# A change to a kernel

A Trainium2 kernel in Tile for eight cores. Each change is traced through the code before it is run; then its result is given, and at the end why.

## The inputs

From the reference program:

~~~python
kernel_name = 'mk_metaformer_d1_conv_nchw96_cbf418'
~~~

The reference program's inputs, by name, type and shape, before any split over the cores:

~~~text
x: bfloat16 [4, 96, 256, 256]
L0_conv_Wv: bfloat16 [96, 96]
L0_conv_bv: bfloat16 [96]
L0_conv_Wqk: bfloat16 [192, 96]
L0_conv_bqk: bfloat16 [192]
L0_conv_Wm1: bfloat16 [2, 256]
L0_conv_bm1: bfloat16 [256]
L0_conv_Wm2: bfloat16 [256, 3]
L0_conv_bm2: bfloat16 [3]
L0_conv_Wdw: bfloat16 [96, 1, 5, 5]
L0_conv_bdw: bfloat16 [96]
L0_conv_Wp: bfloat16 [96, 96]
L0_conv_bp: bfloat16 [96]
L0_ffn_W1: bfloat16 [384, 96]
L0_ffn_b1: bfloat16 [384]
L0_ffn_W2: bfloat16 [96, 384]
L0_ffn_b2: bfloat16 [96]
~~~

## The kernel

This version passes the check below. Parts that the changes do not touch are left out, as marked.

~~~python
import numpy as np
import concourse.bass as bass
from concourse import mybir
from concourse.replica_groups import get_cc_xor_peer_info
BF = mybir.dt.bfloat16
F16 = mybir.dt.float16
F32 = mybir.dt.float32
I16 = mybir.dt.int16
ALU = mybir.AluOpType
ACT = mybir.ActivationFunctionType
AX = mybir.AxisListType
C = 96
HID = 384
NB = 16
T = 2048
SCALE = 32.0 ** -0.5
CHUNKS = [(s,) for s in range(16)]
EARLY = {"x", "sqa", "rb", "vc", "q", "k", "vt", "P", "am", "av", "ar", "at", "rf", "rbf", "Rb"}
MAGIC = 1.5 * 2.0 ** 31
def input_shard_spec():
    return {"x": (("core_a", "core_b"), None, None, None)}
def _consts():
# ... lines 23 to 25 left out
    rel = np.stack([np.repeat(v, 15), np.tile(v, 15)]).astype(np.float32)
# ... lines 27 to 38 left out
def kernel(tc, ins, outs):
# ... lines 40 to 53 left out
    with es:
        cp = es.enter_context(tc.tile_pool(name="consts", bufs=1))
        pp = es.enter_context(tc.tile_pool(name="psum", bufs=1, space=bass.MemoryType.PSUM))
        dp = es.enter_context(tc.tile_pool(name="dram", bufs=1, space=bass.MemoryType.DRAM))
        def W(shape, dt, tag, bufs=1):
            return (wpb if tag in EARLY else pools["late"]).tile(shape, dt, name=tag, tag=tag, bufs=bufs)
        def PS(tag="mm", bufs=3, shape=(128, 512), dt=F32):
            return pp.tile(list(shape), dt, name=tag, tag=tag, bufs=bufs)
        ident = cp.tile([128, 128], BF, name="ident")
        idf16 = cp.tile([128, 128], F16, name="idf16")
        sel = cp.tile([128, 16, 32], BF, name="sel")
        flag = cp.tile([128, 1], F32, name="flag")
        nflag = cp.tile([128, 1], F32, name="nflag")
        ones = cp.tile([128, 1], BF, name="ones")
        pools = {}
        wpb = es.enter_context(tc.tile_pool(name="early", bufs=1))
        def load_rows(dst, i0, n):
            xi = x[0]
            if i0 + n <= 126:
                nc.sync.dma_start(dst, xi[:, bass.ds(hh * 128 + (2 + i0), n), :])
            elif i0 >= 126:
                nc.sync.dma_start(dst, xi[:, bass.ds(hh * (-128) + (128 + i0 - 126), n), :])
            else:
                k = 126 - i0
                load_rows(dst[:, 0:k], i0, k)
                load_rows(dst[:, k:n], 126, n - k)
# ... lines 80 to 83 left out
        stage_pool = tc.tile_pool(name="stage", bufs=1)
        sp = stage_pool.__enter__()
        idst = sp.tile([128, 128], F32, name="idst")
# ... lines 87 to 93 left out
        for nm, key, bkey, r0 in (("q", "L0_conv_Wqk", "L0_conv_bqk", 0), ("k", "L0_conv_Wqk", "L0_conv_bqk", 96), ("v", "L0_conv_Wv", "L0_conv_bv", 0)):
            raw = sp.tile([C, C], BF, name="raw" + nm)
            nc.sync.dma_start(raw[:], ins[key][r0:r0 + C, :])
            s = sp.tile([C, 1], F32, name="rs" + nm)
            nc.vector.tensor_reduce(s[:], raw[:], AX.X, ALU.add)
            nc.vector.tensor_scalar(s[:], s[:], -1.0 / C, None, op0=ALU.mult)
            cen = sp.tile([C, C], F16, name="cen" + nm)
# ... lines 101 to 103 left out
            w = cp.tile([128, C], F16, name="wT" + nm)
            nc.vector.memset(w[C:128, :], 0.0)
            nc.vector.tensor_copy(w[:C, :], ps[:])
            br = sp.tile([C + 1, C], BF, name="br" + nm)
# ... lines 108 to 110 left out
        rawp = sp.tile([C, C], BF, name="rawp")
# ... lines 112 to 114 left out
        wpT = cp.tile([128, C], BF, name="wpT")
        nc.vector.memset(wpT[C:128, :], 0.0)
        nc.vector.tensor_copy(wpT[:C, :], ps[:])
        bdw = sp.tile([C, 1], BF, name="bdw")
        nc.sync.dma_start(bdw[:], ins["L0_conv_bdw"][:].rearrange("(o a) -> o a", a=1))
        bpr = sp.tile([C, 1], BF, name="bpr")
# ... lines 121 to 123 left out
        cvec = cp.tile([C, 1], F32, name="cvec")
        nc.vector.tensor_tensor(cvec[:], ps[:], bpr[:], op=ALU.add)
        def q_mul_tile(dst_f16, src):
            nc.vector.tensor_copy(dst_f16, src)
            nc.vector.tensor_scalar(dst_f16.bitcast(I16), dst_f16.bitcast(I16), MAGIC, MAGIC, op0=ALU.add, op1=ALU.subtract)
        w1T = cp.tile([128, HID], F16, name="w1T")
        nc.vector.memset(w1T[C:128, :], 0.0)
        w2T = cp.tile([128, 3, C], F16, name="w2T")
        for i in range(3):
            r = sp.tile([128, C], BF, name="w1r%d" % i)
            nc.sync.dma_start(r[:], ins["L0_ffn_W1"][i * 128:(i + 1) * 128, :])
            rq = sp.tile([128, C], F16, name="w1q%d" % i)
# ... lines 136 to 139 left out
        r = sp.tile([C, HID], BF, name="w2r")
        nc.sync.dma_start(r[:], ins["L0_ffn_W2"][:, :])
        rq = sp.tile([C, HID], F16, name="w2q")
# ... lines 143 to 147 left out
        b1 = cp.tile([128, 3], F32, name="b1")
        b2 = cp.tile([C, 1], F32, name="b2")
        b1r = sp.tile([128, 3], BF, name="b1r")
        nc.sync.dma_start(b1r[:], ins["L0_ffn_b1"][:].rearrange("(i p) -> p i", p=128))
        b1h = sp.tile([128, 4], F16, name="b1h")
        nc.vector.tensor_copy(b1h[:, 0:3], b1r[:])
        b2r = sp.tile([C, 1], BF, name="b2r")
# ... lines 155 to 160 left out
        relt = sp.tile([2, 225], F32, name="relt")
        nc.sync.dma_start(relt[:], d_rel[:, :])
        wm1r = sp.tile([2, 256], BF, name="wm1r")
        nc.sync.dma_start(wm1r[:], ins["L0_conv_Wm1"][:, :])
        wm1 = sp.tile([2, 256], F32, name="wm1")
        nc.vector.tensor_copy(wm1[:], wm1r[:])
        bm1r = sp.tile([128, 2], BF, name="bm1r")
        nc.sync.dma_start(bm1r[:], ins["L0_conv_bm1"][:].rearrange("(i p) -> p i", p=128))
        bm1 = sp.tile([128, 2], F32, name="bm1")
        nc.vector.tensor_copy(bm1[:], bm1r[:])
        wm2r = sp.tile([128, 2, 3], BF, name="wm2r")
        nc.sync.dma_start(wm2r[:], ins["L0_conv_Wm2"][:, :].rearrange("(i p) h -> p i h", p=128))
        wm2 = sp.tile([128, 2, 3], F16, name="wm2")
        nc.vector.tensor_copy(wm2[:], wm2r[:])
        bm2r = sp.tile([128, 3], BF, name="bm2r")
        nc.sync.dma_start(bm2r[:], ins["L0_conv_bm2"][:].partition_broadcast(128))
        hid = sp.tile([128, 2, 15, 15], F32, name="hid")
        for i in range(2):
            ps = PS(shape=(128, 225))
            nc.tensor.matmul(ps[:], wm1[:, i * 128:(i + 1) * 128], relt[:], start=True, stop=True)
            nc.scalar.activation(hid[:, i].rearrange("p a b -> p (a b)"), ps[:], ACT.Relu, bias=bm1[:, i:i + 1])
        h8 = sp.tile([128, 2, 2, 8, 15, 8], F16, name="h8")
        for b0 in range(8):
            nc.vector.tensor_copy(h8[:, 0, :, b0], hid[:, :, :, b0:b0 + 8])
            nc.vector.tensor_tensor(h8[:, 1, :, b0], hid[:, :, :, b0:b0 + 8], h8[:, 0, :, b0], op=ALU.subtract)
        mc = sp.tile([128, 64], F32, name="mc")
        mr_ = sp.tile([128, 64], F32, name="mr_")
        nc.sync.dma_start(mc[:], d_samec[:, :])
        nc.sync.dma_start(mr_[:], d_diffr[:, :])
        BT = cp.tile([128, 4, 3, 64], F16, name="BT")
        def bias_table():
            psb = PS(shape=(64, 64, 3))
            for n in range(64):
                ny, nx = n // 8, n % 8
                for i in range(4):
                    nc.tensor.matmul(psb[:, n, :], h8[:, i // 2, i % 2, 7 - nx, 7 - ny:15 - ny, :].rearrange("p a b -> p (a b)"), wm2[:, i % 2, :], start=(i == 0), stop=(i == 3))
            bsum = sp.tile([128, 64, 3], F32, name="bsum")
            nc.vector.tensor_tensor(bsum[:64], psb[:], bm2r[:64].unsqueeze(1).to_broadcast([64, 64, 3]), op=ALU.add)
            psb = PS(shape=(128, 64, 3))
            nc.tensor.matmul(psb[64:128].rearrange("p n h -> p (n h)"), idst[:64, :64], bsum[:64].rearrange("p n h -> p (n h)"), start=True, stop=True)
            nc.vector.tensor_copy(bsum[64:128], psb[64:128])
            bh = sp.tile([128, 3, 64], F32, name="bh")
            bt3 = sp.tile([128, 3, 64], F32, name="bt3")
            rowf = sp.tile([128, 64], F32, name="rowf")
            nc.vector.tensor_scalar(rowf[:], mr_[:], flag[:, 0:1], None, op0=ALU.mult)
            nc.vector.tensor_scalar(rowf[:], rowf[:], -1.0, 1.0, op0=ALU.mult, op1=ALU.add)
            nc.vector.tensor_copy(bh[:], bsum[:].rearrange("p n h -> p h n"))
            b3 = [128, 3, 64]
            both = sp.tile([128, 64], F32, name="both")
            nc.vector.tensor_tensor(both[:], mc[:], rowf[:], op=ALU.mult)
            nc.vector.tensor_scalar(BT[:, 0], bh[:], 1.0 / SCALE, None, op0=ALU.mult)
            nc.vector.tensor_tensor(both[:], both[:], rowf[:], op=ALU.subtract)
            nc.vector.tensor_scalar(both[:], both[:], 100.0 / SCALE, None, op0=ALU.mult)
            nc.vector.tensor_scalar(mc[:], mc[:], 100.0 / SCALE, -100.0 / SCALE, op0=ALU.mult, op1=ALU.add)
            nc.vector.tensor_scalar(rowf[:], rowf[:], 100.0, -100.0, op0=ALU.mult, op1=ALU.add)
            nc.vector.tensor_tensor(bt3[:], bh[:], rowf[:].unsqueeze(1).to_broadcast(b3), op=ALU.add)
            nc.vector.tensor_scalar(BT[:, 2], bt3[:], 1.0 / SCALE, None, op0=ALU.mult)
            nc.vector.tensor_copy(BT[:, 1], mc[:].unsqueeze(1).to_broadcast(b3))
            nc.vector.tensor_copy(BT[:, 3], both[:].unsqueeze(1).to_broadcast(b3))
        sels = sp.tile([128, 16, 32], F32, name="sels")
        nc.sync.dma_start(sels[:].rearrange("p a b -> p (a b)"), d_sel[:, :])
        nc.vector.tensor_copy(sel[:], sels[:])
        wdr = sp.tile([C, 5, 5], BF, name="wdr")
        nc.sync.dma_start(wdr[:].rearrange("c a b -> c (a b)"), ins["L0_conv_Wdw"][:, 0, :, :].rearrange("c a b -> c (a b)"))
        Z = [dp.tile([C, 6, 20, 16, 2], BF, name="Zd%d" % i) for i in range(2)]
        def put_z(i, w):
            wi = sp.tile([C, 6, 20, 16, 2], BF, name="wi%d" % i)
            for pq in range(2):
                nc.vector.tensor_copy(wi[:, :, :, :, pq], w[:, pq:pq + 6])
            nc.sync.dma_start(Z[i][:].rearrange("c d r s q -> c (d r s q)"), wi[:].rearrange("c d r s q -> c (d r s q)"))
        wz = sp.tile([C, 7, 20, 16], BF, name="wz")
# ... lines 232 to 239 left out
        CW = cp.tile([128, 3, 32, 128], BF, name="CWt")
        def load_cw(zt, r0, r1, g0=0, g1=32):
            for c_ in range(3):
                for par in range(2):
                    p0 = c_ * 40 + par
                    for t in range(3):
                        d = 3 - 2 * (t - 1) - par
                        m0 = c_ * 32
                        src = zt[:, d, r0:r1].rearrange("(g c) r s q -> c r g (s q)", c=3)[c_]
                        nc.sync.dma_start(CW[p0 + 2 * r0:p0 + 2 * r1 - 1:2, t, g0:g1, m0:m0 + 32], src[:, g0:g1])
        def late_taps():
            wl = sp.tile([C, 7, 20, 16], BF, name="wl")
            nc.vector.tensor_copy(wl[:].rearrange("c d r s -> c (d r s)"), wz[:].rearrange("c d r s -> c (d r s)"))
            for (r, s) in ((14, 10), (14, 11), (15, 11), (12, 12), (13, 12), (13, 13)):
                nc.vector.tensor_scalar(wl[:, :, r, s], wl[:, :, r, s], nflag[:C, 0:1], None, op0=ALU.mult)
            wfl = sp.tile([C, 5, 5], F32, name="wfl")
            nc.vector.tensor_scalar(wfl[:], wdr[:], flag[:C, 0:1], None, op0=ALU.mult)
            for (r, s, dy) in ((12, 10, 4), (11, 11, 4), (12, 11, 3), (15, 12, 1), (16, 12, 0), (15, 13, 0)):
                for dx in range(5):
                    d = 5 - dx
                    nc.vector.tensor_tensor(wl[:, d, r, s:s + 1], wl[:, d, r, s:s + 1], wfl[:, dy, dx:dx + 1], op=ALU.add)
            put_z(1, wl)
            stage_pool.__exit__(None, None, None)
            pools["late"] = es.enter_context(tc.tile_pool(name="late", bufs=1, reuse_waits="tile"))
        Vd = dp.tile([C, 132, 2, 130], BF, name="Vd")
        CVd = [dp.tile([C, 16, 2, 128], BF, name="CVd%d" % u) for u in range(8)]
        r1d = [dp.tile([16, 128], F16, name="r1d%d" % s) for s in range(17)]
        r2d = [dp.tile([16, 128], F16, name="r2d%d" % s) for s in range(16)]
        Rd = [dp.tile([C, 64], BF, name="Rd%d" % s) for s in range(16)]
        chunk_of = {b: c for c, bs in enumerate(CHUNKS) for b in bs}
        mine = [nc.dram_tensor("mine%d" % c, [C, len(bs) * T], BF) for c, bs in enumerate(CHUNKS)]
        every = [nc.dram_tensor("every%d" % c, [8, C, len(bs) * T], BF) for c, bs in enumerate(CHUNKS)]
        mhalf = cp.tile([128, 16], F32, name="mhalf")
        nc.vector.memset(mhalf[:], -0.5)
        xs_t = [cp.tile([128, T], F16, name="xs%d" % i) for i in range(2)]
        ao_t = [cp.tile([128, 8, 256], BF, name="ao%d" % i) for i in range(5)]
        cv_t = [cp.tile([128, 8, 2, 128], BF, name="cv%d" % i) for i in range(1)]
        xe = cp.tile([128, 1024], F16, name="xe")
        tt_t = [cp.tile([128, T], F16, name="tt%d" % i) for i in range(2)]
        ci_t = cp.tile([128, 32, 130], BF, name="ci")
        for t_ in xs_t + [xe]:
            nc.gpsimd.memset(t_[C:128, :].bitcast(F32), 0.0)
            nc.gpsimd.memset(t_[C:C + 1, :], 1.0)
        def clear_pads():
            nc.gpsimd.memset(CW[:].rearrange("p a b c -> p (a b c)").bitcast(F32), 0.0)
            nc.gpsimd.memset(ci_t[96:128].rearrange("p a b -> p (a b)").bitcast(F32), 0.0)
            for t_ in ao_t:
                nc.gpsimd.memset(t_[C:128].rearrange("p a b -> p (a b)").bitcast(F32), 0.0)
            for t_ in cv_t:
                nc.gpsimd.memset(t_[C:128].rearrange("p a b c -> p (a b c)").bitcast(F32), 0.0)
            for t_ in tt_t:
                nc.gpsimd.memset(t_[C:128, :].bitcast(F32), 0.0)
        cen = cp.tile([C, C], F16, name="cen")
        nc.vector.tensor_scalar(cen[:], idf16[:C, :C], 1.0 / C, None, op0=ALU.subtract)
        def evac(e, o, i):
            if e == "v":
                nc.vector.tensor_copy(o, i)
            else:
                nc.scalar.activation(o, i, ACT.Copy)
        class Stats:
            def __init__(self, xt, sq, nch, eps, dtile, tag):
                self.__dict__.update(xt=xt, sq=sq, nch=nch, eps=eps, dt=dtile, tag=tag)
            def mm(self):
                self.st = st = PS(shape=(128, 2, self.nch))
                for c in range(self.nch):
                    sl = slice(c * 128, (c + 1) * 128)
                    nc.tensor.matmul(st[:, 0, c:c + 1], self.xt[:, sl], ones[:C, :], start=True, stop=True)
                    nc.tensor.matmul(st[:, 1, c:c + 1], self.sq[:, sl], ones[:C, :], start=True, stop=True)
            def small(self):
                nch, tag, st = self.nch, self.tag, self.st
                m = W([128, 16], F32, tag + "m", 2)
                v = W([128, 16], F32, tag + "v", 2)
                self.rr = rr = W([128, 32], F16, tag + "r", 2)
                nc.vector.tensor_scalar(m[:, :nch], st[:, 0, :], 1.0 / C, None, op0=ALU.mult)
                nc.vector.tensor_tensor(v[:, :nch], m[:, :nch], m[:, :nch], op=ALU.mult)
                nc.vector.scalar_tensor_tensor(v[:, :nch], st[:, 1, :], 1.0 / C, v[:, :nch], op0=ALU.mult, op1=ALU.subtract)
                nc.vector.tensor_scalar(v[:, :nch], v[:, :nch], 0.0, self.eps, op0=ALU.max, op1=ALU.add)
                nc.gpsimd.tensor_tensor(rr[:, :nch], v[:, :nch], mhalf[:, :nch], op=ALU.pow)
            def fin(self):
                k = self.nch
                tp = PS(shape=(32, 128), dt=F16)
                nc.tensor.transpose(tp[:k, :], self.rr[:, :k], idf16[:])
                ts = W([32, 128], F16, self.tag + "t", 2)
                nc.vector.tensor_copy(ts[:k, :], tp[:k, :])
                nc.sync.dma_start(self.dt[0:k, :], ts[:k, :])
        def vtile():
            vc = W([C, 2216], BF, "vc", 1)
            def view(o):
                return vc[:, o:o + 2080].rearrange("c (r q i) -> c r q i", q=2, i=130)
            return vc, view
        def v_store(vc, view, n, dst_rows):
            nc.gpsimd.tensor_copy(view(0)[:, :n, :, 1:3], view(129)[:, :n, :, 0:2])
            v = view(0)
            nc.gpsimd.tensor_copy(v[:, :n, 0, 0:1], v[:, :n, 0, 2:3])
            nc.gpsimd.tensor_copy(v[:, :n, 1, 0:1], v[:, :n, 1, 1:2])
            nc.gpsimd.tensor_copy(v[:, :n, 0, 129:130], v[:, :n, 0, 128:129])
            nc.gpsimd.tensor_copy(v[:, :n, 1, 129:130], v[:, :n, 1, 127:128])
            for (i0, k0, m) in dst_rows:
                nc.gpsimd.dma_start(Vd[:, i0:i0 + m].rearrange("c r q i -> c (r q i)"), vc[:, k0 * 260:(k0 + m) * 260])
        class Ln1:
            def __init__(self, loads, nrows, dtile, xs):
                self.n = nrows * 256
                self.dt, self.xs, self.nrows = dtile, xs, nrows
                if loads[0][1] - 2 in (0, 8):
                    self.xt = first_x[(loads[0][1] - 2) // 8]
                    return
                self.xt = W([C, T], BF, "x", 3)
                xv = self.xt[:, :self.n].rearrange("c (r w) -> c r w", w=256)
                for (k, i0, m) in loads:
                    load_rows(xv[:, k:k + m], i0, m)
            def square(self):
                sq = W([C, T], BF, "sqa", 1)
                nc.gpsimd.tensor_tensor(sq[:, :self.n], self.xt[:, :self.n], self.xt[:, :self.n], op=ALU.mult)
                self.st = Stats(self.xt, sq, self.n // 128, 1e-6, self.dt, "a")
            def fin(self):
                self.st.fin()
                self.rb = rb = W([C, T], F16, "rb", 2)
                nch = self.n // 128
                nc.sync.dma_start(rb[:, :self.n], self.dt[0:nch, :].rearrange("a b -> (a b)").partition_broadcast(C))
            def apply(self):
                n = self.n
                x3 = self.xt[:, :n].rearrange("c (r w) -> c r w", w=256)
                r3 = self.rb[:, :n].rearrange("c (r w) -> c r w", w=256)
                o3 = self.xs[:C, :n].rearrange("c (w r x) -> c r w x", w=32, x=8)
                def win(a):
                    return a[:, :, 4:252].rearrange("c r (w x) -> c r w x", x=8)
                nc.vector.tensor_tensor(o3[:, :, 0:31, :], win(x3), win(r3), op=ALU.mult)
                nc.vector.tensor_tensor(o3[:, :, 31, 0:4], x3[:, :, 252:256], r3[:, :, 252:256], op=ALU.mult)
                nc.vector.tensor_tensor(o3[:, :, 31, 4:8], x3[:, :, 0:4], r3[:, :, 0:4], op=ALU.mult)
        class Edge(Ln1):
            def __init__(self):
                Ln1.__init__(self, ((0, 0, 2), (2, 130, 2)), 4, r1d[16], xe)
            def v(self):
                vc, view = vtile()
                for k in range(2):
                    ps = PS(shape=(C, 512))
                    nc.tensor.matmul(ps[:].rearrange("c (r w x) -> c r w x", r=2, x=8), wT["v"][:], self.xs[:, 0:1024].rearrange("c (w r x) -> c r w x", w=32, x=8)[:, 2 * k:2 * k + 2], start=True, stop=True)
                    evac("a", view(3)[:, 2 * k:2 * k + 2, :, 0:128].rearrange("c r q i -> c r i q"), ps[:].rearrange("c (r i q) -> c r i q", r=2, q=2))
                v_store(vc, view, 4, ((0, 0, 2), (130, 2, 2)))
        class Band(Ln1):
            def __init__(self, s):
                self.s = s
                self.qkt = [None, None]
                Ln1.__init__(self, ((0, 2 + 8 * s, 8),), 8, r1d[s], xs_t[s % 2])
            def qk(self, hf):
                qk = self.qkt[hf] = {}
                for nm in ("q", "k"):
                    t_ = W([C, 1024], BF, nm, 2)
                    for e in range(2):
                        ps = PS(shape=(C, 512))
                        nc.tensor.matmul(ps[:], wT[nm][:], self.xs[:, hf * 1024 + e * 512:hf * 1024 + (e + 1) * 512], start=True, stop=True)
                        evac("a", t_[:, e * 512:(e + 1) * 512], ps[:])
                        yield
                    qk[nm] = t_
            def vpoly(self):
                xw = self.xs[:].rearrange("c (w r x) -> c r w x", w=32, x=8)
                vc, view = vtile()
                for k in range(4):
                    ps = PS(shape=(C, 512))
                    nc.tensor.matmul(ps[:].rearrange("c (r w x) -> c r w x", r=2, x=8), wT["v"][:], xw[:, 2 * k:2 * k + 2], start=True, stop=True)
                    evac("a", view(3)[:, 2 * k:2 * k + 2, :, 0:128].rearrange("c r q i -> c r i q"), ps[:].rearrange("c (r i q) -> c r i q", r=2, q=2))
                    yield
                v_store(vc, view, 8, ((2 + 8 * self.s, 0, 8),))
            def vtok(self):
                self.vt = vt = W([128, 16, C], BF, "vt", 2)
                for j0 in range(0, 16, 5):
                    nj = min(5, 16 - j0)
                    ps = PS(shape=(128, 5, C))
                    for j in range(nj):
                        nc.tensor.matmul(ps[:, j, :], self.xs[:, (j0 + j) * 128:(j0 + j + 1) * 128], wT["v"][:], start=True, stop=True)
                    evac("v", vt[:, j0:j0 + nj, :], ps[:, :nj, :])
                    yield
            def scores(self, hf):
                if hf == 0:
                    self.P = W([128, 3, 16, 64], BF, "P", 2)
                P, qk = self.P, self.qkt[hf]
                sps = [PS("s", 3, shape=(128, 8, 64)) for _ in range(3)]
                e0 = 2 if self.s == NB - 1 else 0
                for h in range(3):
                    nc.tensor.matmul(sps[h][:], idf16[:], BT[:, e0, h, :].unsqueeze(1).to_broadcast([128, 8, 64]), start=True, stop=False, skip_group_check=True)
                    if hf == 1:
                        nc.tensor.matmul(sps[h][:, 7], idf16[:], BT[:, e0 + 1, h, :], start=False, stop=False, skip_group_check=True)
                yield
                for j in range(8):
                    if j == 4:
                        yield
                    for w2 in range(2):
                        c0 = (2 * j + w2) * 64
                        for h in range(3):
                            nc.tensor.matmul(sps[h][w2 * 64:(w2 + 1) * 64, j, :], qk["k"][32 * h:32 * h + 32, c0:c0 + 64],
                                             qk["q"][32 * h:32 * h + 32, c0:c0 + 64], start=False, stop=True, skip_group_check=True)
                for h in range(3):
                    nc.scalar.activation(P[:, h, hf * 8:hf * 8 + 8, :], sps[h][:], ACT.Exp, scale=SCALE)
                yield
            def sums(self):
                P, s = self.P, self.s
                Rp = PS("pv", 2, shape=(C, 64))
                for j in range(16):
                    for h in range(3):
                        nc.tensor.matmul(Rp[32 * h:32 * h + 32, :], sel[:, j, :], P[:, h, j, :], start=(j == 0), stop=(j == 15), tile_position=(0, 32 * h))
                rf = W([C, 64], F32, "rf", 2)
                nc.vector.reciprocal(rf[:], Rp[:])
                rbf = W([C, 64], BF, "rbf", 2)
                nc.vector.tensor_copy(rbf[:], rf[:])
                nc.sync.dma_start(Rd[s][:, :], rbf[:])
                self.Rb = Rb = W([C, 32, 64], BF, "Rb", 2)
                nc.sync.dma_start(Rb[:].rearrange("p a b -> p (a b)"), Rd[s][:, :].rearrange("(h w) n -> h (w n)", h=3).unsqueeze(1).to_broadcast([3, 32, T]))
            def pv(self, hf):
                P, vt, Rb = self.P, self.vt, self.Rb
                self.ao = ao_t[self.s % 5]
                ao = self.ao[:C]
                for _ in range(1):
# ... lines 452 to 461 left out
                    for w2 in range(2):
                        x0 = hf * 128 + w2 * 8 + 4
                        nj = 7 if (hf == 1 and w2 == 1) else 8
                        rb = Rb[:].rearrange("c (a t) n -> c a t n", t=2)[:, hf * 8:hf * 8 + 8, w2, :]
                        uu = u[w2][:]
                        uv = uu.rearrange("c j (r x) -> c j r x", x=8)
                        rv = rb.rearrange("c j (r x) -> c j r x", x=8)
                        ap0 = ao[:, :, x0:x0 + 8]
                        oap = bass.AP(ap0.tensor, ap0.offset, [list(ap0.ap[0]), [16, nj], list(ap0.ap[1]), list(ap0.ap[2])])
                        nc.vector.tensor_tensor(oap, uv[:, 0:nj], rv[:, 0:nj], op=ALU.mult)
                        if nj == 7:
                            u7 = uu[:, 7, :].rearrange("c (r x) -> c r x", x=8)
                            r7 = rb[:, 7, :].rearrange("c (r x) -> c r x", x=8)
                            nc.vector.tensor_tensor(ao[:, :, 252:256], u7[:, :, 0:4], r7[:, :, 0:4], op=ALU.mult)
                            nc.vector.tensor_tensor(ao[:, :, 0:4], u7[:, :, 4:8], r7[:, :, 4:8], op=ALU.mult)
            def proj_load(self):
                s = self.s
                self.cv = cv_t[0]
                cv = self.cv[:C]
                u, r0 = s // 2, (s % 2) * 8
                nc.sync.dma_start(cv.rearrange("c r q i -> c (r q i)"), CVd[u][:, r0:r0 + 8].rearrange("c r q i -> c (r q i)"))
            def res_load(self):
                s = self.s
                self.xr = xr = W([C, T], BF, "xr", 1)
                load_rows(xr[:].rearrange("c (r w) -> c r w", w=256), 2 + 8 * s, 8)
            def proj(self):
                ao, cv, xr = self.ao, self.cv, self.xr
                self.x1 = x1 = W([C, T], F16, "x1", 3)
                for k in range(4):
                    ps = PS(shape=(C, 512))
                    nc.tensor.matmul(ps[:], wpT[:], ao[:, 2 * k:2 * k + 2, :].rearrange("c r w -> c (r w)"), start=True, stop=False)
                    nc.tensor.matmul(ps[:].rearrange("c (r i q) -> c r i q", r=2, q=2), wpT[:], cv[:, 2 * k:2 * k + 2].rearrange("c r q i -> c r i q"), start=False, stop=True)
                    sl = slice(k * 512, (k + 1) * 512)
                    nc.vector.scalar_tensor_tensor(x1[:, sl], ps[:], cvec[:, 0:1], xr[:, sl], op0=ALU.add, op1=ALU.add)
                    yield
                sq = W([C, T], BF, "sqb", 1)
                nc.gpsimd.tensor_tensor(sq[:], x1[:], x1[:], op=ALU.mult)
                self.st2 = Stats(x1, sq, 16, 1e-5, r2d[self.s], "b")
            def fin2(self):
                self.st2.fin()
                self.rm = rm = W([C, T], F16, "rm", 2)
                nc.sync.dma_start(rm[:], r2d[self.s][:, :].rearrange("a b -> (a b)").partition_broadcast(C))
            def ln2(self):
                x1, rm = self.x1, self.rm
                self.tt = tt_t[self.s % 2]
                tt = self.tt[:C]
                for k in range(4):
                    sl = slice(k * 512, (k + 1) * 512)
                    ps = PS(shape=(C, 512))
                    nc.tensor.matmul(ps[:], cen[:], x1[:, sl], start=True, stop=True)
                    nc.vector.tensor_tensor(tt[:, sl], ps[:], rm[:, sl], op=ALU.mult)
                    yield
                nc.vector.tensor_scalar(tt.bitcast(I16), tt.bitcast(I16), MAGIC, MAGIC, op0=ALU.add, op1=ALU.subtract)
                self.y = [None, None]
            def ffn1(self, k):
                self.y[k] = y = W([128, 3, 1024], F16, "y", 2)
                for i in range(3):
                    for e in range(2):
                        sl = slice(k * 1024 + e * 512, k * 1024 + (e + 1) * 512)
                        ps = PS(shape=(128, 512))
                        nc.tensor.matmul(ps[:], w1T[:, i * 128:(i + 1) * 128], self.tt[:, sl], start=True, stop=True)
                        evac("a", y[:, i, e * 512:(e + 1) * 512], ps[:])
                        yield
                    nc.vector.tensor_scalar(y[:, i], y[:, i], b1[:, i:i + 1], 0.0, op0=ALU.add, op1=ALU.max)
                    nc.vector.tensor_scalar(y[:, i].bitcast(I16), y[:, i].bitcast(I16), MAGIC, MAGIC, op0=ALU.add, op1=ALU.subtract)
            def ffn2(self, k):
                if k == 0:
                    self.z = W([C, T], F16, "z", 1)
                y, z, x1 = self.y[k], self.z, self.x1
                for e in range(2):
                    ps = PS(shape=(C, 512))
                    for i in range(3):
                        nc.tensor.matmul(ps[:], w2T[:, i, :], y[:, i, e * 512:(e + 1) * 512], start=(i == 0), stop=(i == 2))
                    evac("a", z[:, k * 1024 + e * 512:k * 1024 + (e + 1) * 512], ps[:])
                    yield
                if k == 1:
                    nc.vector.tensor_scalar(z[:], z[:], b2[:, 0:1], None, op0=ALU.add)
                    ob = x1[:].bitcast(BF)
                    nc.gpsimd.tensor_tensor(ob, x1[:], z[:], op=ALU.add)
                    c = chunk_of[self.s]
                    o = self.s - CHUNKS[c][0]
                    nc.gpsimd.dma_start(mine[c][:, o * T:(o + 1) * T], ob)
                    nc.gpsimd.dma_start(out[0, :, 4 + 8 * self.s:12 + 8 * self.s, :].rearrange("c r w -> c (r w)"), ob)
        cvs = {}
        def conv_load(u):
            for c_ in range(3):
                src = Vd[:, 16 * u:16 * u + 20].rearrange("(g c) r q i -> c (r q) g i", c=3)[c_]
                nc.sync.dma_start(ci_t[c_ * 40:c_ * 40 + 40, :, :], src)
        def conv(u, g0, g1):
            if g0 == 0:
                cvs[u] = W([C, 32, 128], BF, "co", 1)
            co = cvs[u]
            for g4 in range(g0, g1):
                ps = PS(shape=(128, 4, 128))
                for gg in range(4):
                    g = g4 * 4 + gg
                    for t in range(3):
                        nc.tensor.matmul(ps[:, gg, :], CW[:, t, g, :], ci_t[:, g, t:t + 128], start=(t == 0), stop=(t == 2))
                    if gg == 1:
                        yield
                evac("a", co[:, g4 * 4:g4 * 4 + 4, :], ps[:C])
                yield
            if g1 == 8:
                for c_ in range(3):
                    dst = CVd[u][:].rearrange("(g c) r q i -> c (r q) g i", c=3)[c_]
                    nc.sync.dma_start(dst, co[c_ * 32:c_ * 32 + 32, :, :])
        bands = {}
        def B(s):
            return bands.get(s)
        def run(*gens):
            gens = [g for g in gens if g is not None]
            while gens:
                for g in list(gens):
                    try:
                        next(g)
                    except StopIteration:
                        gens.remove(g)
        def step(t):
            b1_, b2_ = B(t + 1), B(t + 2)
            b0, bp, bf = B(t), B(t - 4), B(t - 5)
            u, odd = (t - 2) // 2, t % 2
            cg = 4 * odd
            def cv(k):
                return conv(u, cg + k, cg + k + 1) if 0 <= u < 8 else None
            def of(b, f, *a):
                return getattr(b, f)(*a) if b else None
            if 0 <= t + 3 < NB and not B(t + 3):
                bands[t + 3] = Band(t + 3)
            run(of(b1_, "qk", 0), cv(0))
            hook(t, 0)
            run(of(b1_, "vpoly"), of(bp, "proj"))
            nb = B(t - 3)
            if nb:
                nb.res_load()
            if b2_:
                b2_.st.mm()
            run(of(b1_, "scores", 0), of(bf, "ln2"))
            if b2_:
                b2_.st.small()
            hook(t, 1)
            run(of(b1_, "qk", 1), of(b1_, "vtok"), cv(1))
            if b2_:
                b2_.fin()
            run(of(bf, "ffn1", 0), cv(2), cv(3))
            if odd and 0 <= u + 1 < 8:
                conv_load(u + 1)
            if u == 6:
                load_cw(Z[1], 11, 17, 16 * odd, 16 * odd + 16)
            if bp:
                bp.st2.mm()
            hook(t, 2)
            run(of(b1_, "scores", 1), of(b0, "pv", 0))
            if bp:
                bp.st2.small()
            run(of(bf, "ffn1", 1), of(b0, "pv", 1))
            if B(t + 3):
                B(t + 3).square()
            hook(t, 3)
            run(of(bf, "ffn2", 0))
            if nb:
                nb.proj_load()
            if bp:
                bp.fin2()
            if b1_:
                b1_.sums()
            run(of(bf, "ffn2", 1))
            if b2_:
                b2_.apply()
        def store(c, r):
            n, r0 = len(CHUNKS[c]) * 8, 132 * (r % 2) + 4 * (1 - r % 2) + 8 * CHUNKS[c][0]
            m = min(n, 256 - r0)
            for (a, k0, k1) in ((r0, 0, m), (0, m, n)):
                if k1 > k0:
                    nc.gpsimd.dma_start(out[r // 2, :, a:a + k1 - k0, :].rearrange("c r w -> c (r w)"), every[c][r][:, k0 * 256:k1 * 256])
        def comm(send, recv, piece):
            if send is None and recv is None:
                return
            for arm in tc.SwitchCoreId([mybir.EngineType.Pool], n=128):
                r = arm.logical % 8
                if r == 0:
                    if recv is None:
                        cc.wait_entry_barrier(synchronizes=[every[send][:, :, :]])
                        continue
                    if piece == 0:
                        cc.wait_inc(cc.sems[recv], 80, acquire=[every[recv][:, :, :]])
                    for r_ in range(2 * piece, 2 * piece + 2):
                        if r_:
                            store(recv, r_)
                elif send is not None:
                    p = get_cc_xor_peer_info(arm.logical, r)
                    cc.remote_dma(every[send][r], mine[send][:, :], remote_sem=cc.sems[send], pid=p.peer_pid,
                                  routing_id=p.peer_routing_id, dma_engine_mask=p.peer_dma_mask)
        def hook(t, piece):
            c = t - 6
            send = c if piece == 0 and 0 <= c < NB else None
            recv = c - 1 if 0 <= c - 1 < NB else None
            comm(send, recv, piece)
        with tc.collective(replica_groups=[list(range(8))], sems=len(CHUNKS), shared_outs=[e[:, :, :] for e in every]) as cc:
            with tc.manual_schedule(engines={mybir.EngineType.PE, mybir.EngineType.Activation, mybir.EngineType.DVE, mybir.EngineType.Pool, mybir.EngineType.SP}):
                for t in range(-3, NB + 5):
                    step(t)
                    if t == -3:
                        bands[1] = Band(1)
                    if t == -2:
                        bias_table()
                        ed = Edge()
                        clear_pads()
                        load_cw(Z[0], 0, 20)
                        ed.square()
                    if t == -1:
                        ed.st.mm()
                        ed.st.small()
                        ed.fin()
                    if t == 0:
                        ed.apply()
                        ed.v()
                        late_taps()
                for t in (NB + 5, NB + 6):
                    for k in range(4):
                        hook(t, k)
~~~

## The check

Each version is built for the chip and then run in the instruction-level simulator with its race detector on. The run must end, and the outputs must be finite and agree with the reference within bounds. A version can fail by a data race, a semaphore race, a deadlock, NaN or inf, wrong values, a read of memory that it has not written, or a refusal by the build. The simulator fills memory that was never written with NaN and refuses most reads of bytes that still belong to an earlier tile. Tile gives a tile its slot at its first write; tiles of one tag take their slots in the order in which the code first writes them, while other ready work may be reordered; a deadlock over slots is found when the kernel is built.

## Change 1, to the kernel above

~~~diff
--- before.py
+++ after.py
@@ -187,7 +187,7 @@
         mr_ = sp.tile([128, 64], F32, name="mr_")
         nc.sync.dma_start(mc[:], d_samec[:, :])
         nc.sync.dma_start(mr_[:], d_diffr[:, :])
-        BT = cp.tile([128, 4, 3, 64], F16, name="BT")
+        EB = cp.tile([128, 4, 3, 64], BF, name="EB")
         def bias_table():
             psb = PS(shape=(64, 64, 3))
             for n in range(64):
@@ -208,15 +208,11 @@
             b3 = [128, 3, 64]
             both = sp.tile([128, 64], F32, name="both")
             nc.vector.tensor_tensor(both[:], mc[:], rowf[:], op=ALU.mult)
-            nc.vector.tensor_scalar(BT[:, 0], bh[:], 1.0 / SCALE, None, op0=ALU.mult)
-            nc.vector.tensor_tensor(both[:], both[:], rowf[:], op=ALU.subtract)
-            nc.vector.tensor_scalar(both[:], both[:], 100.0 / SCALE, None, op0=ALU.mult)
-            nc.vector.tensor_scalar(mc[:], mc[:], 100.0 / SCALE, -100.0 / SCALE, op0=ALU.mult, op1=ALU.add)
-            nc.vector.tensor_scalar(rowf[:], rowf[:], 100.0, -100.0, op0=ALU.mult, op1=ALU.add)
-            nc.vector.tensor_tensor(bt3[:], bh[:], rowf[:].unsqueeze(1).to_broadcast(b3), op=ALU.add)
-            nc.vector.tensor_scalar(BT[:, 2], bt3[:], 1.0 / SCALE, None, op0=ALU.mult)
-            nc.vector.tensor_copy(BT[:, 1], mc[:].unsqueeze(1).to_broadcast(b3))
-            nc.vector.tensor_copy(BT[:, 3], both[:].unsqueeze(1).to_broadcast(b3))
+            nc.scalar.activation(EB[:, 0].rearrange("p h n -> p (h n)"), bh[:].rearrange("p h n -> p (h n)"), ACT.Exp)
+            for i, m_ in ((1, mc), (2, rowf), (3, both)):
+                nc.vector.tensor_scalar(m_[:], m_[:], 100.0, -100.0, op0=ALU.mult, op1=ALU.add)
+                nc.vector.tensor_tensor(bt3[:], bh[:], m_[:].unsqueeze(1).to_broadcast(b3), op=ALU.add)
+                nc.scalar.activation(EB[:, i].rearrange("p h n -> p (h n)"), bt3[:].rearrange("p h n -> p (h n)"), ACT.Exp)
         sels = sp.tile([128, 16, 32], F32, name="sels")
         nc.sync.dma_start(sels[:].rearrange("p a b -> p (a b)"), d_sel[:, :])
         nc.vector.tensor_copy(sel[:], sels[:])
@@ -266,15 +262,13 @@
         r1d = [dp.tile([16, 128], F16, name="r1d%d" % s) for s in range(17)]
         r2d = [dp.tile([16, 128], F16, name="r2d%d" % s) for s in range(16)]
         Rd = [dp.tile([C, 64], BF, name="Rd%d" % s) for s in range(16)]
-        chunk_of = {b: c for c, bs in enumerate(CHUNKS) for b in bs}
-        mine = [nc.dram_tensor("mine%d" % c, [C, len(bs) * T], BF) for c, bs in enumerate(CHUNKS)]
         every = [nc.dram_tensor("every%d" % c, [8, C, len(bs) * T], BF) for c, bs in enumerate(CHUNKS)]
         mhalf = cp.tile([128, 16], F32, name="mhalf")
         nc.vector.memset(mhalf[:], -0.5)
         xs_t = [cp.tile([128, T], F16, name="xs%d" % i) for i in range(2)]
         ao_t = [cp.tile([128, 8, 256], BF, name="ao%d" % i) for i in range(5)]
-        cv_t = [cp.tile([128, 8, 2, 128], BF, name="cv%d" % i) for i in range(1)]
-        xe = cp.tile([128, 1024], F16, name="xe")
+        cv_t = [cp.tile([128, 8, 2, 128], BF, name="cv%d" % i) for i in range(2)]
+        xe = sp.tile([128, 1024], F16, name="xe")
         tt_t = [cp.tile([128, T], F16, name="tt%d" % i) for i in range(2)]
         ci_t = cp.tile([128, 32, 130], BF, name="ci")
         for t_ in xs_t + [xe]:
@@ -353,7 +347,7 @@
                 self.st = Stats(self.xt, sq, self.n // 128, 1e-6, self.dt, "a")
             def fin(self):
                 self.st.fin()
-                self.rb = rb = W([C, T], F16, "rb", 2)
+                self.rb = rb = W([C, T], F16, "rb", 1) if self.nrows == 8 else sp.tile([C, 1024], F16, name="rbe")
                 nch = self.n // 128
                 nc.sync.dma_start(rb[:, :self.n], self.dt[0:nch, :].rearrange("a b -> (a b)").partition_broadcast(C))
             def apply(self):
@@ -414,12 +408,6 @@
                     self.P = W([128, 3, 16, 64], BF, "P", 2)
                 P, qk = self.P, self.qkt[hf]
                 sps = [PS("s", 3, shape=(128, 8, 64)) for _ in range(3)]
-                e0 = 2 if self.s == NB - 1 else 0
-                for h in range(3):
-                    nc.tensor.matmul(sps[h][:], idf16[:], BT[:, e0, h, :].unsqueeze(1).to_broadcast([128, 8, 64]), start=True, stop=False, skip_group_check=True)
-                    if hf == 1:
-                        nc.tensor.matmul(sps[h][:, 7], idf16[:], BT[:, e0 + 1, h, :], start=False, stop=False, skip_group_check=True)
-                yield
                 for j in range(8):
                     if j == 4:
                         yield
@@ -427,9 +415,16 @@
                         c0 = (2 * j + w2) * 64
                         for h in range(3):
                             nc.tensor.matmul(sps[h][w2 * 64:(w2 + 1) * 64, j, :], qk["k"][32 * h:32 * h + 32, c0:c0 + 64],
-                                             qk["q"][32 * h:32 * h + 32, c0:c0 + 64], start=False, stop=True, skip_group_check=True)
+                                             qk["q"][32 * h:32 * h + 32, c0:c0 + 64], start=True, stop=True)
                 for h in range(3):
                     nc.scalar.activation(P[:, h, hf * 8:hf * 8 + 8, :], sps[h][:], ACT.Exp, scale=SCALE)
+                    e0 = 2 if self.s == NB - 1 else 0
+                    nj = 8 if hf == 0 else 7
+                    p1 = P[:, h, hf * 8:hf * 8 + nj, :]
+                    nc.vector.tensor_tensor(p1, p1, EB[:, e0, h, :].unsqueeze(1).to_broadcast([128, nj, 64]), op=ALU.mult)
+                    if hf == 1:
+                        p2 = P[:, h, 15, :]
+                        nc.vector.tensor_tensor(p2, p2, EB[:, e0 + 1, h, :], op=ALU.mult)
                 yield
             def sums(self):
                 P, s = self.P, self.s
@@ -476,17 +471,17 @@
                             nc.vector.tensor_tensor(ao[:, :, 0:4], u7[:, :, 4:8], r7[:, :, 4:8], op=ALU.mult)
             def proj_load(self):
                 s = self.s
-                self.cv = cv_t[0]
+                self.cv = cv_t[self.s % 2]
                 cv = self.cv[:C]
                 u, r0 = s // 2, (s % 2) * 8
                 nc.sync.dma_start(cv.rearrange("c r q i -> c (r q i)"), CVd[u][:, r0:r0 + 8].rearrange("c r q i -> c (r q i)"))
             def res_load(self):
                 s = self.s
-                self.xr = xr = W([C, T], BF, "xr", 1)
+                self.xr = xr = W([C, T], BF, "xr", 2)
                 load_rows(xr[:].rearrange("c (r w) -> c r w", w=256), 2 + 8 * s, 8)
             def proj(self):
                 ao, cv, xr = self.ao, self.cv, self.xr
-                self.x1 = x1 = W([C, T], F16, "x1", 3)
+                self.x1 = x1 = W([C, T], F16, "x1", 4)
                 for k in range(4):
                     ps = PS(shape=(C, 512))
                     nc.tensor.matmul(ps[:], wpT[:], ao[:, 2 * k:2 * k + 2, :].rearrange("c r w -> c (r w)"), start=True, stop=False)
@@ -494,7 +489,7 @@
                     sl = slice(k * 512, (k + 1) * 512)
                     nc.vector.scalar_tensor_tensor(x1[:, sl], ps[:], cvec[:, 0:1], xr[:, sl], op0=ALU.add, op1=ALU.add)
                     yield
-                sq = W([C, T], BF, "sqb", 1)
+                sq = W([C, T], BF, "sqb", 2)
                 nc.gpsimd.tensor_tensor(sq[:], x1[:], x1[:], op=ALU.mult)
                 self.st2 = Stats(x1, sq, 16, 1e-5, r2d[self.s], "b")
             def fin2(self):
@@ -538,9 +533,6 @@
                     nc.vector.tensor_scalar(z[:], z[:], b2[:, 0:1], None, op0=ALU.add)
                     ob = x1[:].bitcast(BF)
                     nc.gpsimd.tensor_tensor(ob, x1[:], z[:], op=ALU.add)
-                    c = chunk_of[self.s]
-                    o = self.s - CHUNKS[c][0]
-                    nc.gpsimd.dma_start(mine[c][:, o * T:(o + 1) * T], ob)
                     nc.gpsimd.dma_start(out[0, :, 4 + 8 * self.s:12 + 8 * self.s, :].rearrange("c r w -> c (r w)"), ob)
         cvs = {}
         def conv_load(u):
@@ -576,89 +568,113 @@
                         next(g)
                     except StopIteration:
                         gens.remove(g)
+        def proj_step(p):
+            return 16 if p in (12, 13) else 17 if p > 13 else p + 4
+        def ffn_step(p):
+            return proj_step(p) + 1
+        def conv_parts(t):
+            if t == 16:
+                return [(7, 0, 8)]
+            u, odd = (t - 2) // 2, t % 2
+            return [(u, 4 * odd, 4 * odd + 4)] if 0 <= u < 7 else []
         def step(t):
-            b1_, b2_ = B(t + 1), B(t + 2)
-            b0, bp, bf = B(t), B(t - 4), B(t - 5)
-            u, odd = (t - 2) // 2, t % 2
-            cg = 4 * odd
+            b0, b1_, b2_ = B(t), B(t + 1), B(t + 2)
+            bps = [bands[p] for p in range(NB) if proj_step(p) == t]
+            bfs = [bands[p] for p in range(NB) if ffn_step(p) == t]
+            more, bfs = bfs[1:], bfs[:1]
+            nbs = [bands[p] for p in range(NB) if proj_step(p) == t + 1]
+            pieces = [(u, g, g + 1) for (u, g0, g1) in conv_parts(t) for g in range(g0, g1)]
+            per = len(pieces) // 4
             def cv(k):
-                return conv(u, cg + k, cg + k + 1) if 0 <= u < 8 else None
+                return seq(*[conv(*a) for a in pieces[per * k:per * (k + 1)]])
+            def seq(*gens):
+                for g in gens:
+                    if g is not None:
+                        yield from g
             def of(b, f, *a):
                 return getattr(b, f)(*a) if b else None
+            def each(bs, f, *a):
+                return seq(*[getattr(b, f)(*a) for b in bs])
             if 0 <= t + 3 < NB and not B(t + 3):
                 bands[t + 3] = Band(t + 3)
+            if b2_:
+                b2_.st.mm()
+                b2_.st.small()
             run(of(b1_, "qk", 0), cv(0))
             hook(t, 0)
-            run(of(b1_, "vpoly"), of(bp, "proj"))
-            nb = B(t - 3)
-            if nb:
-                nb.res_load()
+            run(of(b1_, "vpoly"), each(bps, "proj"))
+            for b in nbs:
+                b.res_load()
             if b2_:
-                b2_.st.mm()
-            run(of(b1_, "scores", 0), of(bf, "ln2"))
-            if b2_:
-                b2_.st.small()
+                b2_.fin()
+            run(of(b1_, "scores", 0), each(bfs, "ln2"))
             hook(t, 1)
             run(of(b1_, "qk", 1), of(b1_, "vtok"), cv(1))
-            if b2_:
-                b2_.fin()
-            run(of(bf, "ffn1", 0), cv(2), cv(3))
-            if odd and 0 <= u + 1 < 8:
-                conv_load(u + 1)
-            if u == 6:
-                load_cw(Z[1], 11, 17, 16 * odd, 16 * odd + 16)
-            if bp:
-                bp.st2.mm()
+            run(each(bfs, "ffn1", 0), seq(cv(2), cv(3)))
+            if t % 2 and 0 <= t - 1 <= 14:
+                conv_load((t - 1) // 2)
+            if t in (14, 15):
+                load_cw(Z[1], 11, 17, 16 * (t % 2), 16 * (t % 2) + 16)
+            for b in bps:
+                b.st2.mm()
             hook(t, 2)
             run(of(b1_, "scores", 1), of(b0, "pv", 0))
-            if bp:
-                bp.st2.small()
-            run(of(bf, "ffn1", 1), of(b0, "pv", 1))
+            for b in bps:
+                b.st2.small()
+            if b2_:
+                b2_.apply()
+            run(each(bfs, "ffn1", 1), of(b0, "pv", 1))
             if B(t + 3):
                 B(t + 3).square()
             hook(t, 3)
-            run(of(bf, "ffn2", 0))
-            if nb:
-                nb.proj_load()
-            if bp:
-                bp.fin2()
+            run(each(bfs, "ffn2", 0))
+            for b in nbs:
+                b.proj_load()
             if b1_:
                 b1_.sums()
-            run(of(bf, "ffn2", 1))
-            if b2_:
-                b2_.apply()
+            run(each(bfs, "ffn2", 1))
+            for b in more:
+                run(b.ln2())
+                run(b.ffn1(0))
+                run(b.ffn1(1))
+                run(b.ffn2(0))
+                run(b.ffn2(1))
+            for b in bps:
+                b.fin2()
         def store(c, r):
             n, r0 = len(CHUNKS[c]) * 8, 132 * (r % 2) + 4 * (1 - r % 2) + 8 * CHUNKS[c][0]
             m = min(n, 256 - r0)
             for (a, k0, k1) in ((r0, 0, m), (0, m, n)):
                 if k1 > k0:
                     nc.gpsimd.dma_start(out[r // 2, :, a:a + k1 - k0, :].rearrange("c r w -> c (r w)"), every[c][r][:, k0 * 256:k1 * 256])
-        def comm(send, recv, piece):
-            if send is None and recv is None:
+        entered = []
+        def comm(sends, recvs, piece):
+            if not sends and not recvs:
                 return
             for arm in tc.SwitchCoreId([mybir.EngineType.Pool], n=128):
                 r = arm.logical % 8
                 if r == 0:
-                    if recv is None:
-                        cc.wait_entry_barrier(synchronizes=[every[send][:, :, :]])
-                        continue
-                    if piece == 0:
-                        cc.wait_inc(cc.sems[recv], 80, acquire=[every[recv][:, :, :]])
-                    for r_ in range(2 * piece, 2 * piece + 2):
-                        if r_:
-                            store(recv, r_)
-                elif send is not None:
-                    p = get_cc_xor_peer_info(arm.logical, r)
-                    cc.remote_dma(every[send][r], mine[send][:, :], remote_sem=cc.sems[send], pid=p.peer_pid,
-                                  routing_id=p.peer_routing_id, dma_engine_mask=p.peer_dma_mask)
+                    if not entered:
+                        cc.wait_entry_barrier(synchronizes=[every[0][:, :, :]])
+                    for c in recvs:
+                        if piece == 0:
+                            cc.wait_inc(cc.sems[c], 80, acquire=[every[c][:, :, :]])
+                        for r_ in range(2 * piece, 2 * piece + 2):
+                            if r_:
+                                store(c, r_)
+                for c in sends:
+                    if r:
+                        p = get_cc_xor_peer_info(arm.logical, r)
+                        cc.remote_dma(every[c][r], bands[c].x1[:].bitcast(BF), remote_sem=cc.sems[c], pid=p.peer_pid,
+                                      routing_id=p.peer_routing_id, dma_engine_mask=p.peer_dma_mask)
+            entered.append(1)
         def hook(t, piece):
-            c = t - 6
-            send = c if piece == 0 and 0 <= c < NB else None
-            recv = c - 1 if 0 <= c - 1 < NB else None
-            comm(send, recv, piece)
+            sends = [p for p in range(NB) if ffn_step(p) + 1 == t] if piece == 0 else []
+            recvs = [p for p in range(NB) if ffn_step(p) + 2 == t]
+            comm(sends, recvs, piece)
         with tc.collective(replica_groups=[list(range(8))], sems=len(CHUNKS), shared_outs=[e[:, :, :] for e in every]) as cc:
             with tc.manual_schedule(engines={mybir.EngineType.PE, mybir.EngineType.Activation, mybir.EngineType.DVE, mybir.EngineType.Pool, mybir.EngineType.SP}):
-                for t in range(-3, NB + 5):
+                for t in range(-3, NB + 3):
                     step(t)
                     if t == -3:
                         bands[1] = Band(1)
@@ -676,6 +692,6 @@
                         ed.apply()
                         ed.v()
                         late_taps()
-                for t in (NB + 5, NB + 6):
+                for t in (NB + 3, NB + 4):
                     for k in range(4):
                         hook(t, k)
~~~

### Trace

1. Hunks in order.
 - `BT` (F16) becomes `EB` (BF), same shape, in `cp`.
 - The bias table tail is now four exponentials, of the plain bias and of three masked biases.
 - `chunk_of` and `mine` are removed; `cv_t` has 2 tiles; `xe` moves to `sp`.
 - `rb` drops to 1 buffer; the edge uses `rbe` in `sp`.
 - `scores` loses its bias matmuls, has `start=True` per block, and multiplies P by `EB` on DVE.
 - `cv_t[self.s % 2]`; `xr` has 2 buffers, `x1` 4, `sqb` 2.
 - `ffn2` no longer writes `mine`.
 - `step` uses `proj_step`, `ffn_step` and `conv_parts`; statistics, `apply` and `fin2` move.
 - `comm` and `hook` use lists and send from `x1`.
 - The loop ends at t=18, with hooks at 19 and 20.

2. Do the masks keep their meaning? Old entry 2 plus entry 3 is 100(rowf-1)+100(both-rowf)=100(both-1), plus the bias. New entry 3 is exp(bh+100·both-100), the same mask. `both` is computed from `mc` and `rowf` before the loop rewrites either, and each is rewritten once. Entries 0, 1 and 2 match likewise. exp(-100) goes to about 0 in bf16 and no operand is infinite. `bt3` is reused between DVE and ACT, which tile dependencies order. Extra bf16 roundings cost about 0.2 to 0.4 percent per weight, partly normalised by the same P in `sums`. All of EB is written after step -2; the first reader is band 0 at t=-1.

3. Does `start=True` per block destroy neighbours in a bank? Each matmul writes [64,64] at rows 64·w2, columns of j. By the Trainium skill's PSUM page, such a start clears bits, not data, over bank × quadrants. Every block is now a complete one-matmul group, so nothing later adds to a cleared bit. Row tiles 32h go to separate tiles `sps[h]`, so no two row tiles share a bank. Exp reads all eight j, all written.

4. P coverage: hf=0 has nj=8 (j 0..7). hf=1 has nj=7 (8..14), and `p2` takes j=15 with entry e0+1, as the old `sps[h][:, 7]` did. Shapes are [128,nj,64] and [128,64]; all operands are SBUF bf16 on DVE.

5. Is there room once `late` is open? Bytes per partition.
 - `late`: co 8192, y 12288, z 4096, x1 16384, xr 8192, sqb 8192, rm 8192, small b tags 2·(64+64+64+256)=896; sum 66432.
 - `early`: x 12288, sqa 4096, rb 4096, vc 4432, q 4096, k 4096, vt 6144, P 12288, a tags 896, rf 512, rbf 256, Rb 8192; sum 61392.
 - `cp`: CW 24576, xs 8192, ao 20480, cv 8192, tt 8192, ci 8320, EB 1536, sel 1024, identities 512, weights 576+192+768+576, cen 192, mhalf 64, scalars about 30; sum 83422.
 - Total 211246 against about 208 KiB. Rounding small tiles up to 32 bytes adds under 200. It fits by about 1.5 KiB unless an omitted line allocates another `cp` tile; those lines are not guessed at.

6. Do `xe` and `rbe` outlive `sp`? `ed.fin` runs after step -1; `ed.apply` and `ed.v` run after step 0, before `late_taps` closes the stage pool. Late tiles are first written at t=2 (`co`) and wait for stage tiles. Closed by `ed.v()` preceding `late_taps()`.

7. One `rb` slot: band t+2 writes it in `fin` and reads it in `apply` of the same step; the edge no longer takes one. Does the earlier `apply` overwrite live xs? At step t it writes xs[t%2]; band t's readers (qk, vpoly, vtok) ran in step t-1, while band t+1 uses the other tile.

8. `sqa`, one slot, around the edge: B1's square in step -2, the edge's after it, B2's in step -1. The edge's waits for B1's `mm`, now first on PE in step -1. B2's waits for `ed.st.mm()` after step -1. PE work between (`sums` of band 0) needs ACT and DVE but no Pool work after B2's square. B1's pow follows the edge square on Pool, which waits only on PE work already ahead. No cycle. For x: Band 3 at t=0 needs B1's slot, freed by its apply at -1; Band 4 can take B2's, freed by its apply at 0.

9. Schedule tail. proj: 11 at 15; 12, 13 at 16; 14, 15 at 17. ffn: 11 at 16; 12, 13 at 17; 14, 15 at 18.
 - xr: step 15 runs proj(11), then loads 12 and 13 into two slots; step 16 repeats for 14, 15.
 - rm: fin2(12), fin2(13) end step 16, after ln2(11). fin2(14), fin2(15) end step 17, after ln2 of 12 and of 13 in `more`.
 - y: 13's ffn1 follows 12's ffn2, so both slots are free; z likewise.
 - PSUM `mm`: two st2 tiles are held at t=16, 17, when scores and pv are absent, leaving one slot free.
 - b tags have two buffers for two bands.

10. Convolution: for u=0..6, four pieces per step, per=1. At t=16, eight pieces of u=7, per=2. CVd[6] is stored at t=15, before `proj_load` of 12 and 13 ends that step; CVd[7] at t=16, before that of 14, 15. `conv_load(7)` at t=15 follows u=6's last piece and band 15's v at t=14. CW halves reload at t=14 (0..16) and 15 (16..32), each after u=6 has read that half.

11. Is x1 overwritten while a send reads it? Sends: p at p+6 through p=11 at 17; 12, 13 at 18; 14, 15 at 19. With four slots, proj(p) follows p-4. Normally proj is at p+4 and the send of p-4 was at p+2. Tightest: proj(15) at step 17 needs band 11, sent in `hook(17, 0)`, emitted before the proj run. So the wait points backward. The write of `ob` precedes the send and is tracked through the tile. The remote DMA's read of x1 has to hold the slot until the data has left; Tile tracks accessors of a tile, but the printed lines do not show `remote_dma`'s local completion.

12. Counts: receive p happens at ffn_step+2, i.e. p+7, then 19 and 20, one step after the send; the final hooks cover both. Semaphore c is used once. Does 80 still fit? Seven senders give 80 if their masks hold, say, three of 16 and four of 8 engines. The shape [96,2048] is unchanged and 96 divides by both. The source being SBUF gives no printed reason to change that count. Pieces 0..3 store r_ 1..7 for each receive.

13. The entry barrier: the first call is t=6 with `sends=[0]`, no receives; core 0 waits, then `entered` is filled after the arms. Same place as before. Senders never wait for core 0's stores, so Pool waits close no cycle.

14. Forecast: no certain fault was found. Riskiest is the direct send from x1, closed by four slots and `hook(17, 0)` standing before `proj` of 15; after it, the narrow space. A pass is forecast, the residual risk being slot release after a remote DMA.

Verdict before the run: it passes the check (chance of passing: 71 in 100).

### Result

The version passed the check.

## Why change 1 passed

A near version deadlocked:

~~~text
concourse.bass_interp.DeadlockException: Deadlock detected!
Tile xr_11921 (needed by I-11922, InstDMACopy from kernel.py::73) is waiting for a slot of tag 'xr' (without tag= or offset=, a tile's tag is its name) of pool 'late' (bufs=1); all of that tag's slots are held by xr_11919.
If the tiles on a line above must be live at the same time, raise bufs= for their tag or give some of them another tag.
Core 0, ins I-12031, InstDMACopy from kernel.py::559 deadlocked waiting for instruction I-11922, InstDMACopy from kernel.py::73 to start in instruction I-12031
[cut]
~~~

From that version to this one:

~~~diff
--- before.py
+++ after.py
@@ -269,5 +269,5 @@
         ao_t = [cp.tile([128, 8, 256], BF, name="ao%d" % i) for i in range(5)]
         cv_t = [cp.tile([128, 8, 2, 128], BF, name="cv%d" % i) for i in range(2)]
-        xe = cp.tile([128, 1024], F16, name="xe")
+        xe = sp.tile([128, 1024], F16, name="xe")
         tt_t = [cp.tile([128, T], F16, name="tt%d" % i) for i in range(2)]
         ci_t = cp.tile([128, 32, 130], BF, name="ci")
@@ -348,5 +348,5 @@
             def fin(self):
                 self.st.fin()
-                self.rb = rb = W([C, T], F16, "rb", 2)
+                self.rb = rb = W([C, T], F16, "rb", 1) if self.nrows == 8 else sp.tile([C, 1024], F16, name="rbe")
                 nch = self.n // 128
                 nc.sync.dma_start(rb[:, :self.n], self.dt[0:nch, :].rearrange("a b -> (a b)").partition_broadcast(C))
@@ -478,5 +478,5 @@
             def res_load(self):
                 s = self.s
-                self.xr = xr = W([C, T], BF, "xr", 1)
+                self.xr = xr = W([C, T], BF, "xr", 2)
                 load_rows(xr[:].rearrange("c (r w) -> c r w", w=256), 2 + 8 * s, 8)
             def proj(self):
@@ -490,5 +490,5 @@
                     nc.vector.scalar_tensor_tensor(x1[:, sl], ps[:], cvec[:, 0:1], xr[:, sl], op0=ALU.add, op1=ALU.add)
                     yield
-                sq = W([C, T], BF, "sqb", 1)
+                sq = W([C, T], BF, "sqb", 2)
                 nc.gpsimd.tensor_tensor(sq[:], x1[:], x1[:], op=ALU.mult)
                 self.st2 = Stats(x1, sq, 16, 1e-5, r2d[self.s], "b")
@@ -582,4 +582,5 @@
             bps = [bands[p] for p in range(NB) if proj_step(p) == t]
             bfs = [bands[p] for p in range(NB) if ffn_step(p) == t]
+            more, bfs = bfs[1:], bfs[:1]
             nbs = [bands[p] for p in range(NB) if proj_step(p) == t + 1]
             pieces = [(u, g, g + 1) for (u, g0, g1) in conv_parts(t) for g in range(g0, g1)]
@@ -633,4 +634,10 @@
                 b1_.sums()
             run(each(bfs, "ffn2", 1))
+            for b in more:
+                run(b.ln2())
+                run(b.ffn1(0))
+                run(b.ffn1(1))
+                run(b.ffn2(0))
+                run(b.ffn2(1))
             for b in bps:
                 b.fin2()
~~~

The risk is two bands sharing one step. `proj_step` gives 16 for bands 12 and 13 and 17 for 14 and 15, so at t=15 `nbs` holds two bands, and `for b in nbs: b.res_load()` writes two `xr` tiles before any `proj` of step 16 reads the first. `W([C, T], BF, "xr", 2)` gives each its own slot. Their previous holders, bands 10 and 11, were read by `proj` in steps 14 and 15, the latter before these loads.

With `bufs=1` the near version deadlocked: `xr_11921` wanted the slot held by `xr_11919`. These are likely bands 13 and 12, the first pair. The slot frees only after `proj(12)`. The second load sat on the SP queue, whose order is fixed by `manual_schedule`, so later SP work waited behind it: I-12031, whose line 559 is the `CVd[u]` store closing `conv`, and then `proj_load` of band 12. `proj(12)` needs that load, so the cycle closes.

The deciding rule, from the message and the code: tiles live together need as many slots as there are of them. The old kernel was safe at one slot because `nb` was a single band. The `more` lines meet the same rule for `y` and `z`: without them both bands of a step write four `y` tiles before the first `ffn2`, with two slots, though the message does not reach that far. The near version failed when it was built, so nothing reached a chip. Chip behaviour of this version: not run.

The trace in hindsight. The forecast was right. Step 9 decided it: "then loads 12 and 13 into two slots", with bands 14 and 15 in step 16. It did not name the SP queue as what a single slot would block. Recounted: 211246 bytes, the `x1` release at t=17, and the receives at 19 and 20 all hold. Step 5 excluded possible unseen `cp` tiles, and the build settles that the space fits. Step 11 left the release of `x1` after `remote_dma` open; the detector reported nothing there, and the chip is not run. Step 12's split of 80 into "three of 16 and four of 8" engines is a guess the pass does not confirm. Step 8 rested on the left-out `first_x` lines.

To carry over. When a schedule change lets two bands load in one step, count the tiles of each tag written before their first release, and check what queues behind a load that finds no slot, above all the work that would free it.
